# A change to a kernel

A Trainium2 kernel in raw Bass. Each change is traced through the code before it is run; then its result is given, and at the end why.

## The inputs

From the reference program:

~~~python
kernel_name = 'mk_prb_d1_jaxref_r4_4ffff2'
~~~

The reference program's inputs, by name, type and shape:

~~~text
L0_attn_x: float32 [16, 512, 256]
L0_attn_log_lambda: float32 [64]
L0_attn_B_w: float32 [64, 256]
L0_attn_C_w: float32 [256, 64]
L0_attn_D_skip: float32 [256]
L0_attn_ssm_norm_w: float32 [256]
L0_attn_ffn_norm_w: float32 [256]
L0_attn_w1: float32 [688, 256]
L0_attn_w2: float32 [256, 688]
L0_attn_w3: float32 [688, 256]
L0_ffn_gate_w: float32 [32, 256]
L0_ffn_gate_bias: float32 [32]
L0_ffn_w_gate: float32 [32, 128, 256]
L0_ffn_w_up: float32 [32, 128, 256]
L0_ffn_w_down: float32 [32, 256, 128]
L0_ffn_sh_gate: float32 [256, 256]
L0_ffn_sh_up: float32 [256, 256]
L0_ffn_sh_down: float32 [256, 256]
~~~

## The kernel

This version passes the check below. Parts that the changes do not touch are left out, as marked.

~~~python
from contextlib import ExitStack
import concourse.bass as bass
from concourse import mybir
P = 128
F32 = mybir.dt.float32
BF16 = mybir.dt.bfloat16
U32 = mybir.dt.uint32
ALU = mybir.AluOpType
ACT = mybir.ActivationFunctionType
AX_X = mybir.AxisListType.X
ds = bass.ds
D = 256
DC = D // P
N_STATE = 64
D_FF = 688
FT = -(-D_FF // P)
E = 32
# ... lines 18 to 28 left out
GT = 4
G = GT * P
class Steps:
    def __init__(self, eng, sem):
        self.eng, self.sem, self.n = eng, sem, 0
# ... lines 34 to 38 left out
def build(nc, x, log_lambda, BT, CT, D_skip, ssm_w, ssm_w_col, ffn_w_col, w13T, w2T, gateT, gate_bias, wexp,
          shguT, shdT, out):
    T = x.shape[0]
    NT = T // P
    GROUPS = T // G
    HALVES = 2
    HT = NT // HALVES
    HW = HT * E
    NTILE = HT * K + E
    PAIRS = NTILE // 2
    ALL = HALVES * PAIRS
# ... lines 50 to 55 left out
    FIRST = 9
    LATE = range(FIRST, GROUPS)
    QUARTER = HT // 4
    assert GROUPS == 16 and NT == 64 and CH == 8 and NTILE % 2 == 0
# ... lines 60 to 65 stand in the diff
            return ctx.enter_context(nc.sbuf_tensor(name, shape, dt))
        def sem(name):
            return ctx.enter_context(nc.semaphore(name))
        def sems(name, n):
            return [sem(f"{name}{j}") for j in range(n)]
        big = sb("big", [P, E * WEXP])
        AT_X = 11264
        AT_ROWS = AT_X + 4 * GT * D
        assert AT_ROWS + HT * ROW == E * WEXP
        xr = [big[:, AT_X + j * GT * D:AT_X + (j + 1) * GT * D].rearrange("p (t d) -> p t d", d=D) for j in range(4)]
        xe = sb("xe", [P, HT * ROW])
        rows_of = [big[:, AT_ROWS:].rearrange("p (t w) -> p t w", w=ROW), xe[:, :].rearrange("p (t w) -> p t w", w=ROW)]
        gathered_at = [xe[:, j * K * D:(j + 1) * K * D].rearrange("p (k d) -> p k d", d=D) for j in range(RING)]
        part_tile = [xe[:, (RING * K + j) * D:(RING * K + j + 1) * D] for j in range(RING)]
        w13 = sb("w13", [P, 2, DC, D_FF])
# ... lines 81 to 89 stand in the diff
        bias_row = sb("bias_row", [P, E])
        loglam = sb("loglam", [N_STATE, 1])
        lam = sb("lam", [N_STATE, 1])
        lam_b = sb("lam_b", [N_STATE, G])
        ident = sb("ident", [P, P])
        before = sb("before", [P, P], BF16)
        ones_bf = sb("ones_bf", [P, P], BF16)
        zeros_bf = sb("zeros_bf", [P, P], BF16)
        ln_eps = sb("ln_eps", [P, 1])
        rms_eps = sb("rms_eps", [P, 1])
        slots = sb("slots", [P, NT, K], U32)
        te_row = sb("te_row", [1, 2 * HALVES * NTILE], U32)
        te_u = sb("te_u", [P, 2, TE_C], U32)
        bn6 = sb("bn6", [P, 2, GT, 6])
        mv = sb("mv", [P, NT, 2])
        rstd = sb("rstd", [P, NT])
        nmr = sb("nmr", [P, NT])
        rinv = sb("rinv", [P, NT])
        ssz = sb("ssz", [P, GT])
        rz = sb("rz", [P, GT])
# ... lines 110 to 114 left out
        logits = scratch(NT * E)
        scores = scratch(NT * E)
        sc, work, sel, table, wt = (scratch(HW) for _ in range(5))
# ... lines 118 to 121 left out
        top_slots = scratch(HT * K)
        ne, ntf, endt, base, nt_f, ones_e, full_f, full, unused_f, unused_i = (scratch(E) for _ in range(10))
        nt_u, full_u, unused_u = nt_f.bitcast(U32), full_f.bitcast(U32), unused_i.bitcast(U32)
        in_part = nt_f
        den = scratch(HT)
# ... lines 127 to 131 left out
        pad_starts = [scratch(E).bitcast(U32) for _ in range(HALVES)]
        ssmw_row = wt[:, 0:D]
        hi01, lo01, hi23, lo23 = (work[:, k * HT * NG:(k + 1) * HT * NG] for k in range(4))
        gs, rank, beats = (sel[:, k * HT * NG:(k + 1) * HT * NG] for k in range(3))
        gs_tg, rank_tg, beats_tg = (a.rearrange("p (t g) -> p t g", g=NG) for a in (gs, rank, beats))
        def te(a):
# ... lines 138 to 144 stand in the diff
            at[0] += n
# ... lines 146 to 152 stand in the diff
        at_zT = at[0]
        zT = take(DC * G).rearrange("p (c n) -> p c n", c=DC)
        HR = 3
        h = [take(G) for _ in range(HR)]
        gate = [take(G) for _ in range(2)]
        part_early = [take(GT * D).rearrange("p (t d) -> p t d", d=D) for _ in range(2)]
# ... lines 159 to 165 stand in the diff
        eg = [take(2 * P).rearrange("p (s n) -> p s n", n=P) for _ in range(2)]
        assert at[0] <= at_zT
        at[0] = at_zT
        ey = [take(2 * D).rearrange("p (s d) -> p s d", d=D) for _ in range(RING)]
        wgu = [take(4 * INNER * 2).rearrange("p (s w) -> p s w", s=2) for _ in range(2)]
        eh = [take(2 * P).rearrange("p (s n) -> p s n", n=P) for _ in range(2)]
        xn_late = big[:, 0:GT * D].rearrange("p (t d) -> p t d", d=D)
        part_late = [big[:, (1 + j) * GT * D:(2 + j) * GT * D].rearrange("p (t d) -> p t d", d=D) for j in range(3)]
        ps = ctx.enter_context(nc.psum_tensor("ps", [P, 8, 512], F32))
        x_loaded = sems("x_loaded", 4)
        router_loaded = sem("router_loaded")
# ... lines 177 to 185 left out
        a0_xn_dve = sem("a0_xn_dve")
        a0_xn_act = sem("a0_xn_act")
# ... lines 188 to 194 stand in the diff
        scores_ready = sem("scores_ready")
        rms_x_ready = sem("rms_x_ready")
        bT_folded = sem("bT_folded")
# ... lines 198 to 203 left out
        padded = sems("padded", HALVES)
# ... lines 205 to 207 left out
        te_stored = sems("te_stored", HALVES)
        te_loaded = sem("te_loaded")
# ... lines 210 to 218 stand in the diff
        x_used = sem("x_used")
        rms_z_ready = sem("rms_z_ready")
# ... lines 221 to 223 left out
        gu_ready = sem("gu_ready")
        gate_ready = sem("gate_ready")
# ... lines 226 to 228 left out
        part_stored = sems("part_stored", 2)
        scattered = [sems(f"scattered{h_}_", 4) for h_ in range(HALVES)]
        wexp_loaded = sem("wexp_loaded")
        rows_loaded = sems("rows_loaded", RING)
# ... lines 233 to 239 left out
        ey_act = sem("ey_act")
        ey_dve = sem("ey_dve")
        ey_stored = sems("ey_stored", RING)
        gathered = sems("gathered", RING)
        part_loaded = sems("part_loaded", RING)
# ... lines 245 to 251 stand in the diff
        def group_rows(t, g):
            return t[g * G:(g + 1) * G, :].rearrange("(t p) d -> p t d", p=P)
# ... lines 254 to 264 left out
        def combine_after(n):
            return [i for i in range(HT) if PAIRS + 6 + i * 13 // 3 == n]
# ... lines 267 to 273 left out
        def _(sp):
            def load_x(n, g):
                sp.dma_start(xr[n % 4], group_rows(x, g)).then_inc(x_loaded[n % 4], 16)
            def load_x_a0(n):
                if n >= 4:
# ... lines 279 to 288 stand in the diff
                             (cT[:, :], CT), (ffnw_col[:, :], ffn_w_col),
                             (shgu[:, :, :, :], shguT), (w13[:, :, :, :], w13T),
                             (w2[:, 0:FT - 1, :], w2T[0:(FT - 1) * P, :].rearrange("(f p) d -> p f d", p=P)),
                             (w2[0:D_FF - (FT - 1) * P, FT - 1, :], w2T[(FT - 1) * P:, :]),
                             (shd[:, :, :], shdT)):
# ... lines 294 to 299 stand in the diff
                             .rearrange("(t p) w -> p t w", p=P),
                             pad_row.unsqueeze(1).to_broadcast([P, E, ROW])).then_inc(padded[half], 16)
# ... lines 302 to 307 left out
            def turn_tile_experts(half):
# ... lines 309 to 312 left out
                for k in range(2):
                    at_row = (k * HALVES + half) * NTILE
                    sp.dma_start(te_row[:, at_row:at_row + NTILE], te_dram[half, k:k + 1, 0:NTILE]
                                 ).then_inc(te_loaded, 16)
            def load_wexp(lo, hi):
                sp.dma_start(big[:, lo:hi], wexp[:, lo:hi]).then_inc(wexp_loaded, 16)
            def store_part(g):
                sp.wait_ge(part_ready, g + 1)
# ... lines 321 to 326 stand in the diff
                store_part(g)
                if g == 1:
                    turn_tile_experts(0)
                if g == 3:
                    store_padding(1, range(E))
                if g == 4:
# ... lines 333 to 339 left out
            sp.wait_ge(x_used, FIRST)
            load_wexp(AT_X, AT_ROWS)
            sp.wait_ge(xposed, FIRST)
# ... lines 343 to 345 left out
            store_part(FIRST - 1)
# ... lines 347 to 355 left out
            sp.wait_ge(zposed, FIRST)
            sp.wait_ge(gu_ready, CH * (FIRST - 1) + 2)
            sp.wait_ge(rms_z_ready, FIRST)
            for n in range(RING):
                load_rows(n)
            for par in range(2):
                sp.wait_ge(part_stored[par], 16 * len(range(par, FIRST, 2)))
            for n in range(ALL):
                sp.wait_ge(ey_act, n + 1)
                sp.wait_ge(ey_dve, n + 1)
# ... lines 366 to 368 left out
                if n + RING < ALL:
# ... lines 370 to 374 left out
            assert not combine_after(ALL - 2) and not combine_after(ALL - 1)
            sp.wait_ge(wgu_ready, ALL)
            for g in range(FIRST, FIRST + 4):
# ... lines 378 to 384 stand in the diff
                        sp.wait_ge(x_used, g + 1)
                        load_x(g + 4, g + 4)
            for t in range(GT):
                store_out((GROUPS - 1) * GT + t)
            for q in range(RING):
                sp.wait_ge(out_stored[q], 16 * (NT // RING))
        @block.gpsimd
        def _(pool):
            step = Steps(pool, pool_step)
            step.done(nc.gpsimd.memset(ident[:, :], 0.0))
# ... lines 395 to 398 left out
            nc.gpsimd.memset(rms_eps[:, :], RMS_EPS)
            step.wait()
            nc.gpsimd.affine_select(out=ident[:, :], in_=ident[:, :], compare_op=ALU.not_equal, fill=1.0, base=0,
# ... lines 402 to 409 left out
            nc.gpsimd.memset(restart_et.rearrange("p (e t) -> p e t", t=HT)[:, :, 0:1], 0.0
# ... lines 411 to 418 left out
            for half in range(HALVES):
# ... lines 420 to 422 left out
                for t in range(HT):
                    for k in range(K):
                        pool.indirect_dma_start(
                            out=sorted_rows[half],
                            out_offset=bass.IndirectOffsetOnAxis(ap=slots[:, half * HT + t, k:k + 1], axis=0),
                            in_=rows_of[half][:, t, :], in_offset=None).then_inc(scattered[half][t // QUARTER], 16)
            scattered_all(pool, 1)
            for half in range(HALVES):
                results_stored(pool, PAIRS * (half + 1))
                for i in range(half * HT, (half + 1) * HT):
# ... lines 433 to 437 left out
                            in_offset=bass.IndirectOffsetOnAxis(ap=slots[:, i, k:k + 1], axis=0)
                        ).then_inc(gathered[i % RING], 16)
# ... lines 440 to 446 stand in the diff
                nc.scalar.activation(rstd[:, g * GT:(g + 1) * GT], mv[:, g * GT:(g + 1) * GT, 1], ACT.Sqrt,
                                     bias=ln_eps[:, :]).then_inc(std_ready, 1)
            def a0_normalise(g):
                act.wait_ge(nmr_ready, g + 1)
                for t in range(GT // 2, GT):
                    i = g * GT + t
                    last = nc.scalar.activation(xn_a0(g)[:, t, :], xr[g % 4][:, t, :],
                                                ACT.Identity, bias=nmr[:, i:i + 1], scale=rstd[:, i:i + 1])
# ... lines 455 to 457 left out
            def a0_copy(g):
                act.wait_ge(a0_xposed, g + 1)
                for c in range(DC):
                    last = nc.scalar.activation(a0_xT[g % 2][:, c, :], ps[:, 2 * (g % 2) + c, :], ACT.Copy)
# ... lines 462 to 468 stand in the diff
                                     ).then_inc(logits_kept, 1)
            for g in range(-3, GROUPS):
                if 0 <= g + 2 < GROUPS:
                    a0_normalise(g + 2)
                if 0 <= g + 1 < GROUPS:
                    a0_copy(g + 1)
                if 0 <= g + 3 < GROUPS:
                    a0_std(g + 3)
                if g >= 0:
# ... lines 478 to 485 stand in the diff
                for c in range(DC):
                    last = nc.scalar.activation(xT[:, c, :], ps[:, c, :], ACT.Copy)
                last.then_inc(xT_ready, 1)
            def rms_z(n):
# ... lines 490 to 494 left out
                nc.scalar.activation(ssz[:, :], ssz[:, :], ACT.Sqrt, bias=rms_eps[:, :], scale=1.0 / D
                                     ).then_inc(rms_z_ready, 1)
            def zT_copy(n):
                act.wait_ge(zposed, n + 1)
                for c in range(DC):
                    last = nc.scalar.activation(zT[:, c, :], ps[:, c, :], ACT.Copy)
                last.then_inc(zT_ready, 1)
            def gate_tile(g, s):
# ... lines 503 to 507 left out
                nc.scalar.activation(gate[s % 2][0:m, :], ps[0:m, 2 + 2 * (s % 2), :], ACT.Silu
                                     ).then_inc(gate_ready, 1)
            def act_group(g, more):
                for s in range(CH):
                    gate_tile(g, s)
                    if more and s == 1:
                        xT_copy(g + 1)
                    if more and s == 5:
                        rms_z(g + 1)
                if more:
                    zT_copy(g + 1)
            xT_copy(0)
            act.wait_ge(consts_loaded, 16 * CONSTS)
            nc.scalar.activation(lam[:, :], loglam[:, :], ACT.Sigmoid).then_inc(lam_ready, 1)
            act.wait_ge(logits_kept, GROUPS)
            nc.scalar.activation(scores, logits, ACT.Sigmoid).then_inc(scores_ready, 1)
            rms_z(0)
            zT_copy(0)
            for g in range(FIRST):
                act_group(g, g + 1 < FIRST)
            regs = [[act.alloc_register(f"act_expert{j}_{k}") for k in range(4)] for j in range(3)]
            def load_experts(n):
                act.load(regs[n // 2 % 3], te_row[0:1, HALVES * NTILE + 2 * n:HALVES * NTILE + 2 * n + 4])
            def rT_copy(n):
                act.wait_ge(rposed, n + 1)
                nc.scalar.activation(rT[n % 2], ps[:, n % 2, :], ACT.Copy).then_inc(rT_ready, 1)
            def e_gate(n):
                act.wait_ge(egu_ready, n + 1)
                nc.scalar.activation(
                    eg[n % 2], ps[:, 2 + n % 2, :].rearrange("p (s u i) -> p s u i", s=2, u=2)[:, :, 0, :], ACT.Silu
                ).then_inc(eg_ready, 1)
            def e_out(n):
# ... lines 540 to 543 left out
                nc.scalar.activation(ey[n % RING][:, 0, :], ps[:, 4 + 2 * (n % 2), 0:D], ACT.Copy,
                                     scale=rows[n % RING][:, 0, ds(e + D, 1)]).then_inc(ey_act, 1)
            act.wait_ge(te_loaded, 16 * 2 * HALVES)
            for par in range(2):
                act.wait_ge(part_stored[par], 16 * len(range(par, FIRST, 2)))
            rT_copy(0)
            for n in range(ALL):
# ... lines 551 to 553 left out
                if n + 1 < ALL:
# ... lines 555 to 557 left out
            e_out(ALL - 1)
            act.wait_ge(ey_dve, ALL)
            xT_copy(FIRST)
            results_stored(act, ALL)
            rms_z(FIRST)
            zT_copy(FIRST)
            for g in LATE:
                act_group(g, g + 1 < GROUPS)
        @block.vector
        def _(dve):
            step = Steps(dve, dve_step)
            tt, tsc = nc.vector.tensor_tensor, nc.vector.tensor_scalar
            def do(ins):
                step.done(ins)
                step.wait()
            def a0_stats(g):
# ... lines 574 to 577 left out
                for t in range(GT):
                    last = nc.vector.bn_aggr(mv[:, g * GT + t, :], bn6[:, g % 2, t, :])
                do(last)
                dve.sem_inc(var_ready, 1)
            def normalise(dst, src, g, tiles):
                for t in range(tiles):
                    i = g * GT + t
                    last = tsc(dst[:, t, :], src[:, t, :], rstd[:, i:i + 1], nmr[:, i:i + 1], ALU.mult, ALU.add)
                return last
            def a0_normalise(g):
                of_g = slice(g * GT, (g + 1) * GT)
                dve.wait_ge(std_ready, g + 1)
                do(nc.vector.reciprocal(rstd[:, of_g], rstd[:, of_g]))
                do(nc.vector.scalar_tensor_tensor(nmr[:, of_g], mv[:, of_g, 0], -1.0, rstd[:, of_g],
                                                  ALU.mult, ALU.mult))
# ... lines 593 to 603 stand in the diff
                do(tt(te(sc), scores_of(half), bias_row[:, :].unsqueeze(1).to_broadcast([P, HT, E]), ALU.add))
                v = [sc.rearrange("p (n j) -> p n j", j=EG)[:, :, j] for j in range(EG)]
# ... lines 606 to 609 left out
            def r_groups():
# ... lines 611 to 614 left out
                do(tt(gs, gs, hi01, ALU.add))
# ... lines 616 to 618 left out
            def r_ranks(s):
                do(tt(beats_tg[:, :, 0:NG - s], gs_tg[:, :, 0:NG - s], gs_tg[:, :, s:NG], ALU.is_ge))
                do(tt(rank_tg[:, :, s:NG], rank_tg[:, :, s:NG], beats_tg[:, :, 0:NG - s], ALU.add))
                do(tt(rank_tg[:, :, 0:NG - s], rank_tg[:, :, 0:NG - s], beats_tg[:, :, 0:NG - s], ALU.subtract))
            def r_mask():
                do(tsc(beats, rank, float(TOP_GROUPS), None, ALU.is_lt))
                do(tt(masked.rearrange("p (n j) -> p n j", j=EG), sc.rearrange("p (n j) -> p n j", j=EG),
                      beats.unsqueeze(2).to_broadcast([P, HT * NG, EG]), ALU.mult))
# ... lines 627 to 634 left out
            def r_select():
                step.wait()
                tt(sel_et.rearrange("p (e t) -> p t e", t=HT), te(repl), te(masked), ALU.not_equal
# ... lines 638 to 650 left out
            def r_bases(half):
# ... lines 652 to 667 left out
                tsc(pad_starts[half], full, float(P), None, ALU.mult).then_inc(starts_ready, 1)
# ... lines 669 to 728 left out
                    r_bases(half)
            def a1_norm(g):
# ... lines 731 to 745 stand in the diff
                                                          rinv[:, n * GT + t:n * GT + t + 1],
                                                          skip_w[:, :], ALU.mult, ALU.mult)
                do(last)
                do(tt(z, z, xn_of(n), ALU.add))
                dve.wait_ge(y_ready, n + 1)
                for b in range(2):
                    last = tt(x1[:, 2 * b:2 * b + 2, :], z[:, 2 * b:2 * b + 2, :],
                              ps[:, b, :].rearrange("p (t d) -> p t d", d=D), ALU.add)
                last.then_inc(x1_ready, 1)
                dve.wait_ge(x1_ready, n + 1)
                dve.wait_ge(x_loaded[n % 4], 16 * ((GROUPS + n) // 4 + 1))
                if 2 <= n < FIRST:
                    dve.wait_ge(part_stored[n % 2], 16 * (n // 2))
                tt(part_of(n), x_of(n), x1, ALU.add).then_inc(x_used, 1)
            def make_z(n):
                dve.wait_ge(rms_z_ready, n + 1)
                do(nc.vector.reciprocal(rz[:, :], ssz[:, :]))
                for t in range(GT):
                    last = tsc(z[:, t, :], x1[:, t, :], rz[:, t:t + 1], None, ALU.mult)
                last.then_inc(z_ready, 1)
            def h_tile(g, s):
# ... lines 767 to 771 left out
                tt(h[c % HR][0:m, :], gate[s % 2][0:m, :], ps[0:m, 3 + 2 * (s % 2), :], ALU.mult).then_inc(h_made, 1)
            def finish_part(g):
                dve.wait_ge(down_done, CH * (g + 1))
                for b in range(2):
                    last = tt(part_of(g)[:, 2 * b:2 * b + 2, :], part_of(g)[:, 2 * b:2 * b + 2, :],
                              ps[:, 6 + b, :].rearrange("p (t d) -> p t d", d=D), ALU.add)
# ... lines 778 to 780 left out
            def combine(i):
                y = gathered_at[i % RING]
                dve.wait_ge(gathered[i % RING], 16 * K * (i // RING + 1))
                do(tt(y[:, 0:4, :], y[:, 0:4, :], y[:, 4:8, :], ALU.add))
                do(tt(y[:, 0:2, :], y[:, 0:2, :], y[:, 2:4, :], ALU.add))
                do(tt(y[:, 0, :], y[:, 0, :], y[:, 1, :], ALU.add))
# ... lines 787 to 791 left out
                tt(y[:, 0, :], y[:, 0, :], rest, ALU.add).then_inc(summed, 1)
            def dve_group(g, more):
                if more:
                    a1_norm(g + 1)
                for s in range(CH):
                    h_tile(g, s)
                    if g < FIRST:
                        route(g, s)
# ... lines 800 to 807 stand in the diff
                    if more and s == 6:
                        make_z(g + 1)
# ... lines 810 to 826 stand in the diff
            for c in range(DC):
                for m in range(2):
                    last = tsc(w13[:, m, c, :], w13[:, m, c, :], ffnw_col[:, c:c + 1], None, ALU.mult)
            last.then_inc(w13_folded, 1)
            make_x1(0)
            make_z(0)
            for g in range(FIRST):
                dve_group(g, g + 1 < FIRST)
            offsets = [[dve.alloc_register(f"dve_offset{j}_{k}") for k in range(4)] for j in range(3)]
            experts = [[dve.alloc_register(f"dve_expert{j}_{k}") for k in range(4)] for j in range(3)]
            def load_tables(n):
                dve.load(offsets[n // 2 % 3], te_row[0:1, 2 * n:2 * n + 4])
                dve.load(experts[n // 2 % 3], te_row[0:1, HALVES * NTILE + 2 * n:HALVES * NTILE + 2 * n + 4])
# ... lines 840 to 846 left out
            def e_hidden(n):
# ... lines 848 to 850 left out
                tt(eh[n % 2], eg[n % 2], ps[:, 2 + n % 2, :].rearrange("p (s u i) -> p s u i", s=2, u=2)[:, :, 1, :],
                   ALU.mult).then_inc(eh_ready, 1)
            def e_out(n):
# ... lines 854 to 857 left out
                tsc(ey[n % RING][:, 1, :], ps[:, 5 + 2 * (n % 2), 0:D], rows[n % RING][:, 1, ds(e + D, 1)], None,
                    ALU.mult).then_inc(ey_dve, 1)
            dve.wait_ge(te_loaded, 16 * 2 * HALVES)
            dve.wait_ge(wexp_loaded, 16 * WEXP_LOADS)
            for par in range(2):
                dve.wait_ge(part_stored[par], 16 * len(range(par, FIRST, 2)))
            load_tables(0)
            copy_weights(0)
            for n in range(ALL):
                if n + 1 < ALL:
# ... lines 868 to 873 left out
                for i in combine_after(n):
                    combine(i)
# ... lines 876 to 882 stand in the diff
            results_stored(dve, ALL)
            for g in LATE:
                dve_group(g, g + 1 < GROUPS)
            for t in range(GT):
                combine((GROUPS - 1) * GT + t)
        @block.tensor
        def _(pe):
            mm, tp = nc.tensor.matmul, nc.tensor.transpose
            def a0_transpose(g):
                pe.wait_ge(a0_xn_dve, g + 1)
                pe.wait_ge(a0_xn_act, g + 1)
                src = rows_of[g // 8][:, g % 8 * GT:(g % 8 + 1) * GT, 0:D]
                for c in range(DC):
                    for t in range(GT):
                        last = tp(ps[:, 2 * (g % 2) + c, t * P:(t + 1) * P], src[:, t, c * P:(c + 1) * P], ident[:, :])
                last.then_inc(a0_xposed, 1)
# ... lines 899 to 922 stand in the diff
                mm(ps[:, 2 + 2 * b, :], ones_bf[:, :], cols, start=True, stop=True)
                mm(ps[:, 3 + 2 * b, :], before[:, :], cols, start=True, stop=True).then_inc(ranks_ready, 1)
            def transpose_group(src, posed):
                for c in range(DC):
                    for t in range(GT):
                        last = tp(ps[:, c, t * P:(t + 1) * P], src[:, t, c * P:(c + 1) * P], ident[:, :])
                last.then_inc(posed, 1)
            def transpose_x(n):
                if n in LATE:
                    pe.wait_ge(xn_ready, n - FIRST + 1)
                transpose_group(xn_of(n), xposed)
# ... lines 934 to 951 stand in the diff
                    last = mm(ps[:, t // 2, (t % 2) * D:(t % 2 + 1) * D], hs[:, t * P:(t + 1) * P], cT[:, :],
                              start=True, stop=True)
                last.then_inc(y_ready, 1)
            def gu_product(g, s):
# ... lines 956 to 959 left out
                src = xT if s < 2 else zT
                w = shgu if s < 2 else w13
                lo = P * (s if s < 2 else s - 2)
                for u in range(2):
                    for c in range(DC):
                        last = mm(ps[0:m, 2 + 2 * (s % 2) + u, :], w[:, u, c, lo:lo + m], src[:, c, :],
                                  start=c == 0, stop=c == DC - 1)
                last.then_inc(gu_ready, 1)
            def down_product(g, s):
                c = CH * g + s
                pe.wait_ge(h_made, c + 1)
                if s == 0:
                    if g > 0:
                        pe.wait_ge(part_ready, g)
                    for b in range(2):
                        mm(ps[:, 6 + b, :], zeros_bf[:, :],
                           ident[:, :].bitcast(BF16).unsqueeze(1).to_broadcast([P, 2, 2 * P]), start=True, stop=False)
                m = f_rows(s)
                w = shd[:, s, :] if s < 2 else w2[0:m, s - 2, :]
                for t in range(GT):
                    last = mm(ps[:, 6 + t // 2, (t % 2) * D:(t % 2 + 1) * D], h[c % HR][0:m, t * P:(t + 1) * P], w,
                              start=False, stop=s == CH - 1 and t % 2 == 1)
                last.then_inc(down_done, 1)
            def pe_group(g, more):
                for s in range(CH):
# ... lines 985 to 987 left out
                        pe.wait_ge(zT_ready, g + 1)
                    gu_product(g, s)
# ... lines 990 to 1000 stand in the diff
                if more:
                    transpose_z(g + 1)
                down_product(g, CH - 1)
                if g in (0, 3):
                    pe.wait_ge(sel_et_ready, g // 3 + 1)
                    pe.wait_ge(h_made, CH * (g + 1))
                    rank_product(g // 3, 0)
# ... lines 1008 to 1021 stand in the diff
            def load_offsets(n):
                pe.load(regs[n // 2 % 3], te_row[0:1, 2 * n:2 * n + 4])
            def r_transpose(n):
                pe.wait_ge(rows_loaded[n % RING], 16 * (n // RING + 1))
                for s in range(2):
                    for c in range(DC):
                        j = 2 * s + c
                        last = tp(ps[:, n % 2, j * P:(j + 1) * P], rows[n % RING][:, s, c * P:(c + 1) * P], ident[:, :])
                last.then_inc(rposed, 1)
            def e_gu(n):
                pe.wait_ge(rT_ready, n + 1)
                pe.wait_ge(wgu_ready, n + 1)
                for s in range(2):
                    for u in range(2):
                        for c in range(DC):
                            at_w = (2 * c + u) * INNER
                            last = mm(ps[:, 2 + n % 2, (2 * s + u) * P:(2 * s + u + 1) * P],
                                      wgu[n % 2][:, s, at_w:at_w + INNER],
                                      rT[n % 2][:, (2 * s + c) * P:(2 * s + c + 1) * P],
                                      start=c == 0, stop=c == DC - 1)
                last.then_inc(egu_ready, 1)
            def e_down(n):
                if n >= 2:
                    pe.wait_ge(ey_act, n - 1)
                    pe.wait_ge(ey_dve, n - 1)
                pe.wait_ge(eh_ready, n + 1)
                for s in range(2):
                    at_w = pe.snap(regs[n // 2 % 3][2 * (n % 2) + s], min_val=0, max_val=(E - 1) * WEXP)
                    last = mm(ps[:, 4 + 2 * (n % 2) + s, 0:D], eh[n % 2][:, s, :], big[:, ds(at_w + 2 * D, D)],
                              start=True, stop=True)
                last.then_inc(ey_ready, 1)
            pe.wait_ge(te_loaded, 16 * 2 * HALVES)
            pe.wait_ge(zT_ready, FIRST)
            pe.wait_ge(part_ready, FIRST)
            r_transpose(0)
            pe.wait_ge(wexp_loaded, 16 * WEXP_LOADS)
            for n in range(ALL):
# ... lines 1059 to 1061 left out
                if n + 1 < ALL:
                    r_transpose(n + 1)
                if n >= 1:
# ... lines 1065 to 1072 stand in the diff
            pe.wait_ge(ey_dve, ALL)
            for g in LATE:
                pe_group(g, g + 1 < GROUPS)
def kernel(**inputs):
# ... lines 1077 to 1083 left out
    gu = gu.reshape(DC, P, E, 2 * INNER).transpose(1, 2, 0, 3).reshape(P, E, DC * 2 * INNER)
    wexp = np.concatenate([gu, a["f_w_down"].transpose(2, 0, 1)], axis=2).reshape(P, E * WEXP)
    arrays = {
        "x": a["x"].reshape(-1, D),
        "log_lambda": a["log_lambda"],
        "BT": split(a["B_w"].T),
        "CT": a["C_w"].T,
        "D_skip": a["D_skip"],
        "ssm_w": a["ssm_norm_w"],
        "ssm_w_col": a["ssm_norm_w"].reshape(DC, P).T,
        "ffn_w_col": a["ffn_norm_w"].reshape(DC, P).T,
        "w13T": np.stack([split(a["w1"].T), split(a["w3"].T)], axis=1),
        "w2T": a["w2"].T,
        "gateT": split(a["f_gate_w"].T),
# ... lines 1098 to 1104 left out
    args = [nc.dram_tensor(k, v.shape, mybir.dt.from_np(v.dtype), kind="ExternalInput").ap()
            for k, v in arrays.items()]
    out = nc.dram_tensor("out", arrays["in_x"].shape, F32, kind="ExternalOutput").ap()
# ... lines 1108 to 1110 left out
~~~

## The check

Each version is built for the chip and then run in the instruction-level simulator with its race detector on. The run must end, and the outputs must be finite and agree with the reference within bounds. A version can fail by a data race, a semaphore race, a deadlock, NaN or inf, wrong values, a read of memory that it has not written, or a refusal by the build. The simulator fills memory that was never written with NaN and refuses most reads of bytes that still belong to an earlier tile.

## Change 1, to the kernel above

~~~diff
--- before.py
+++ after.py
@@ -60,6 +60,8 @@
     sorted_rows = [nc.dram_tensor(f"sorted_rows{h_}", [SPAN, ROW], F32).ap() for h_ in range(HALVES)]
     results = [nc.dram_tensor(f"results{h_}", [NSLOT, D], F32).ap() for h_ in range(HALVES)]
     parts = nc.dram_tensor("parts", [T, D], F32).ap()
+    bu_dram = nc.dram_tensor("bu_dram", [GROUPS, N_STATE, G], F32).ap()
+    rinv_dram = nc.dram_tensor("rinv_dram", [NT, P], F32).ap()
     te_dram = nc.dram_tensor("te_dram", [HALVES, 2, P * TE_C], U32).ap()
     with ExitStack() as ctx:
         def sb(name, shape, dt=F32):
@@ -81,9 +83,8 @@
         w2 = sb("w2", [P, FT, D])
         shgu = sb("shgu", [P, 2, DC, SHARED])
         shd = sb("shd", [P, SHARED // P, D])
-        bT = sb("bT", [P, DC, N_STATE])
+        first_w = sb("first_w", [P, DC, N_STATE + E])
         cT = sb("cT", [N_STATE, D])
-        gT = sb("gT", [P, DC, E])
         skip_w = sb("skip_w", [P, D])
         ssmw_col = sb("ssmw_col", [P, DC])
         ffnw_col = sb("ffnw_col", [P, DC])
@@ -138,7 +139,7 @@
             return a.rearrange("p (t e) -> p t e", e=E)
         def scores_of(h):
             return te(scores)[:, h * HT:(h + 1) * HT, :]
-        ARENA = 9472
+        ARENA = 9728
         arena = sb("arena", [P, ARENA])
         at[0] = 0
         def take(n):
@@ -146,7 +147,7 @@
             assert at[0] <= ARENA
             return arena[:, at[0] - n:at[0]]
         xT = take(DC * G).rearrange("p (c n) -> p c n", c=DC)
-        bu = take(GT * N_STATE).rearrange("p (t n) -> p t n", n=N_STATE)
+        bu = take(G)[0:N_STATE, :]
         hs = take(G)[0:N_STATE, :]
         x1 = take(GT * D).rearrange("p (t d) -> p t d", d=D)
         z = take(GT * D).rearrange("p (t d) -> p t d", d=D)
@@ -159,7 +160,8 @@
         assert at[0] == ARENA
         at[0] = at_zT
         a0_xT = [take(DC * G).rearrange("p (c n) -> p c n", c=DC) for _ in range(2)]
-        a0_lT = [take(G)[0:E, :] for _ in range(2)]
+        a0_first = [take(G)[0:N_STATE + E, :] for _ in range(2)]
+        rinvT = take(P)[0:HT, :]
         at[0] = 0
         rows = [take(2 * ROW).rearrange("p (s w) -> p s w", w=ROW) for _ in range(RING)]
         rT = [take(2 * D) for _ in range(2)]
@@ -188,7 +190,13 @@
         a0_xposed = sem("a0_xposed")
         a0_xT_ready = sem("a0_xT_ready")
         a0_products_ready = sem("a0_products_ready")
-        a0_lT_ready = sem("a0_lT_ready")
+        a0_first_ready = sem("a0_first_ready")
+        bu_stored = sems("bu_stored", 2)
+        rinv_ready = sem("rinv_ready")
+        rinv_posed = sem("rinv_posed")
+        rinvT_ready = sem("rinvT_ready")
+        rinv_stored = sem("rinv_stored")
+        bu_loaded = sem("bu_loaded")
         a0_logits_ready = sem("a0_logits_ready")
         logits_kept = sem("logits_kept")
         ms_x_ready = sem("ms_x_ready")
@@ -210,9 +218,6 @@
         xn_ready = sem("xn_ready")
         xposed = sem("xposed")
         xT_ready = sem("xT_ready")
-        bu_ready = sem("bu_ready")
-        bu_scaled = sem("bu_scaled")
-        buT_ready = sem("buT_ready")
         hs_ready = sem("hs_ready")
         y_ready = sem("y_ready")
         x1_ready = sem("x1_ready")
@@ -245,7 +250,8 @@
         summed = sem("summed")
         out_stored = sems("out_stored", RING)
         block = ctx.enter_context(nc.Block())
-        CONSTS = 13
+        FIRSTS = 3
+        CONSTS = 11
         WEXP_LOADS = 1 + 1 + 4
         def f_rows(s):
             return P if s < CH - 1 else D_FF - (FT - 1) * P
@@ -279,10 +285,25 @@
                     sp.wait_ge(a0_xn_dve, n - 3)
                     sp.wait_ge(a0_xn_act, n - 3)
                 load_x(n, n % GROUPS)
+            def store_bu(g):
+                sp.wait_ge(a0_first_ready, g + 1)
+                sp.dma_start(bu_dram[g], a0_first[g % 2][0:N_STATE, :]).then_inc(bu_stored[g % 2], 16)
+            def store_rinv(half):
+                sp.wait_ge(rinvT_ready, half + 1)
+                sp.dma_start(rinv_dram[half * HT:(half + 1) * HT, :], rinvT).then_inc(rinv_stored, 16)
+            def load_bu(n):
+                sp.wait_ge(bu_stored[n % 2], 16 * (n // 2 + 1))
+                sp.wait_ge(rinv_stored, 16 * (n // 8 + 1))
+                if n:
+                    sp.wait_ge(y_ready, n)
+                sp.dma_start(bu, bu_dram[n]).then_inc(bu_loaded, 16)
+                sp.dma_start(hs, rinv_dram[n * GT:(n + 1) * GT, :].rearrange("t p -> (t p)").partition_broadcast(N_STATE)
+                             ).then_inc(bu_loaded, 16)
             for n in range(8):
                 load_x_a0(n)
-            for dst, src in ((bT[:, :, :], BT), (ssmw_col[:, :], ssm_w_col),
-                             (skip_w[:, :], D_skip.partition_broadcast(P)),
+                if n >= 5:
+                    store_bu(n - 5)
+            for dst, src in ((skip_w[:, :], D_skip.partition_broadcast(P)),
                              (ssmw_row, ssm_w.partition_broadcast(P)),
                              (loglam[:, :], log_lambda.rearrange("(n a) -> n a", a=1)),
                              (bias_row[:, :], gate_bias.partition_broadcast(P)),
@@ -294,6 +315,14 @@
                 sp.dma_start(dst, src).then_inc(consts_loaded, 16)
             for n in range(8, GROUPS + 4):
                 load_x_a0(n)
+                if n < GROUPS + 3:
+                    store_bu(n - 5)
+                if n == 14:
+                    store_rinv(0)
+            load_bu(0)
+            for g in range(GROUPS - 2, GROUPS):
+                store_bu(g)
+            store_rinv(1)
             sp.wait_ge(routing_consts_made, 1)
             for half in range(HALVES):
                 sp.dma_start(sorted_rows[half][HT * K * P:NSLOT, :]
@@ -321,6 +350,7 @@
                 sp.dma_start(group_rows(parts, g), part_of(g)).then_inc(part_stored[g % 2], 16)
             store_padding(0, range(E // 2))
             for g in range(FIRST - 1):
+                load_bu(g + 1)
                 if g + 4 < FIRST:
                     sp.wait_ge(x_used, g + 1)
                     load_x(g + 4, g + 4)
@@ -378,7 +408,12 @@
                 load_x(g, g)
             for i in range(HT, HT + GT):
                 load_part(i)
+            sp.wait_ge(ey_act, ALL)
+            sp.wait_ge(ey_dve, ALL)
+            load_bu(FIRST)
             for g in LATE:
+                if g + 1 < GROUPS:
+                    load_bu(g + 1)
                 for t in range(GT):
                     store_out((g - 1) * GT + t)
                     if t == 2 and g + 4 < GROUPS:
@@ -440,7 +475,9 @@
         @block.scalar
         def _(act):
             step = Steps(act, act_step)
-            act.dma_start(gT[:, :, :], gateT).then_inc(router_loaded, 16)
+            act.dma_start(first_w[:, :, N_STATE:], gateT).then_inc(router_loaded, 16)
+            act.dma_start(first_w[:, :, 0:N_STATE], BT).then_inc(router_loaded, 16)
+            act.dma_start(ssmw_col[:, :], ssm_w_col).then_inc(router_loaded, 16)
             act.wait_ge(consts_made, 1)
             def a0_std(g):
                 act.wait_ge(var_ready, g + 1)
@@ -462,7 +499,19 @@
                 last.then_inc(a0_xT_ready, 1)
             def a0_copy_products(g):
                 act.wait_ge(a0_products_ready, g + 1)
-                nc.scalar.activation(a0_lT[g % 2], ps[0:E, 4 + g % 2, :], ACT.Copy).then_inc(a0_lT_ready, 1)
+                if g >= 2:
+                    act.wait_ge(bu_stored[g % 2], 16 * (g // 2))
+                nc.scalar.activation(a0_first[g % 2], ps[0:N_STATE + E, 4 + g % 2, :], ACT.Copy
+                                     ).then_inc(a0_first_ready, 1)
+            def rms_x(half):
+                of = slice(half * HT, (half + 1) * HT)
+                act.wait_ge(ms_x_ready, half + 1)
+                nc.scalar.activation(rinv[:, of], rinv[:, of], ACT.Sqrt, bias=rms_eps[:, :]).then_inc(rms_x_ready, 1)
+            def copy_rinv(half):
+                act.wait_ge(rinv_posed, half + 1)
+                if half:
+                    act.wait_ge(rinv_stored, 16)
+                nc.scalar.activation(rinvT, ps[0:HT, 6, 2 * P:3 * P], ACT.Copy).then_inc(rinvT_ready, 1)
             def a0_keep_logits(g):
                 act.wait_ge(a0_logits_ready, g + 1)
                 nc.scalar.activation(logits[:, g * GT * E:(g + 1) * GT * E], ps[:, 6 + g % 2, 0:GT * E], ACT.Copy
@@ -478,8 +527,13 @@
                     a0_copy_products(g)
                 if g >= 1:
                     a0_keep_logits(g - 1)
-            act.wait_ge(ms_x_ready, 1)
-            nc.scalar.activation(rinv[:, :], rinv[:, :], ACT.Sqrt, bias=rms_eps[:, :]).then_inc(rms_x_ready, 1)
+                if g == 6:
+                    rms_x(0)
+                if g == 8:
+                    copy_rinv(0)
+                if g == GROUPS - 2:
+                    rms_x(1)
+            copy_rinv(1)
             a0_keep_logits(GROUPS - 1)
             def xT_copy(n):
                 act.wait_ge(xposed, n + 1)
@@ -593,11 +647,31 @@
                 dve.sem_inc(nmr_ready, 1)
                 normalise(rows_of[g // 8][:, g % 8 * GT:(g % 8 + 1) * GT, 0:D], xr[g % 4], g, GT // 2
                           ).then_inc(a0_xn_dve, 1)
+            def rms_x(half):
+                of = slice(half * HT, (half + 1) * HT)
+                do(tt(rinv[:, of], mv[:, of, 1], rstd[:, of], ALU.mult))
+                tt(rinv[:, of], rinv[:, of], rstd[:, of], ALU.mult).then_inc(ms_x_ready, 1)
+            def invert_rms_x(half):
+                of = slice(half * HT, (half + 1) * HT)
+                dve.wait_ge(rms_x_ready, half + 1)
+                nc.vector.reciprocal(rinv[:, of], rinv[:, of]).then_inc(rinv_ready, 1)
             for g in range(-4, GROUPS - 2):
                 if g + 2 >= 0:
                     a0_normalise(g + 2)
                 if g + 4 < GROUPS:
                     a0_stats(g + 4)
+                if g == -3:
+                    dve.wait_ge(router_loaded, 16 * FIRSTS)
+                    for c in range(DC):
+                        last = tsc(first_w[:, c, 0:N_STATE], first_w[:, c, 0:N_STATE], ssmw_col[:, c:c + 1], None,
+                                   ALU.mult)
+                    last.then_inc(bT_folded, 1)
+                if g == 5:
+                    rms_x(0)
+                if g == 6:
+                    invert_rms_x(0)
+            rms_x(1)
+            invert_rms_x(1)
             def r_pairs(half):
                 dve.wait_ge(scores_ready, 1)
                 dve.wait_ge(routing_consts_made, 1)
@@ -731,15 +805,10 @@
                 if g in LATE:
                     dve.wait_ge(x_loaded[g % 4], 16 * ((GROUPS + g) // 4 + 1))
                     normalise(xn_late, x_of(g), g, GT).then_inc(xn_ready, 1)
-            def bu_scale(n):
-                dve.wait_ge(bu_ready, n + 1)
-                tt(bu, ps[:, 0, 0:GT * N_STATE].rearrange("p (t n) -> p t n", n=N_STATE),
-                   rinv[:, n * GT:(n + 1) * GT].unsqueeze(2).to_broadcast([P, GT, N_STATE]), ALU.mult
-                   ).then_inc(bu_scaled, 1)
             def scan(n):
-                dve.wait_ge(buT_ready, n + 1)
-                nc.vector.tensor_tensor_scan(hs, lam_b[:, :], ps[0:N_STATE, 1, :], 0.0, ALU.mult, ALU.add
-                                             ).then_inc(hs_ready, 1)
+                dve.wait_ge(bu_loaded, 32 * (n + 1))
+                do(tt(bu, bu, hs, ALU.mult))
+                nc.vector.tensor_tensor_scan(hs, lam_b[:, :], bu, 0.0, ALU.mult, ALU.add).then_inc(hs_ready, 1)
             def make_x1(n):
                 for t in range(GT):
                     last = nc.vector.scalar_tensor_tensor(z[:, t, :], xn_of(n)[:, t, :],
@@ -800,8 +869,6 @@
                     elif s % 2 == 1:
                         combine((g - 1) * GT + s // 2)
                     if more and s == 2:
-                        bu_scale(g + 1)
-                    if more and s == 3:
                         scan(g + 1)
                     if more and s == 4:
                         make_x1(g + 1)
@@ -810,17 +877,10 @@
                 finish_part(g)
                 if g < FIRST:
                     route_late(g)
-            do(tt(rinv[:, :], mv[:, :, 1], rstd[:, :], ALU.mult))
-            tt(rinv[:, :], rinv[:, :], rstd[:, :], ALU.mult).then_inc(ms_x_ready, 1)
             dve.wait_ge(consts_loaded, 16 * CONSTS)
-            for c in range(DC):
-                last = tsc(bT[:, c, :], bT[:, c, :], ssmw_col[:, c:c + 1], None, ALU.mult)
-            last.then_inc(bT_folded, 1)
             do(nc.vector.memset(lam_b[:, :], 1.0))
             do(tt(skip_w[:, :], skip_w[:, :], ssmw_row, ALU.mult))
-            dve.wait_ge(rms_x_ready, 1)
-            do(nc.vector.reciprocal(rinv[:, :], rinv[:, :]))
-            bu_scale(0)
+            dve.wait_ge(rinv_ready, 2)
             dve.wait_ge(lam_ready, 1)
             do(tsc(lam_b[:, :], lam_b[:, :], lam[:, :], None, ALU.mult))
             scan(0)
@@ -876,7 +936,6 @@
             e_out(ALL - 1)
             dve.wait_ge(ey_act, ALL)
             a1_norm(FIRST)
-            bu_scale(FIRST)
             scan(FIRST)
             make_x1(FIRST)
             make_z(FIRST)
@@ -899,24 +958,35 @@
             def a0_router(g):
                 pe.wait_ge(a0_xT_ready, g + 1)
                 for c in range(DC):
-                    last = mm(ps[0:E, 4 + g % 2, :], gT[:, c, :], a0_xT[g % 2][:, c, :], start=c == 0, stop=c == DC - 1)
+                    last = mm(ps[0:N_STATE + E, 4 + g % 2, :], first_w[:, c, :], a0_xT[g % 2][:, c, :], start=c == 0, stop=c == DC - 1)
                 last.then_inc(a0_products_ready, 1)
             def a0_logits(g):
-                pe.wait_ge(a0_lT_ready, g + 1)
+                pe.wait_ge(a0_first_ready, g + 1)
+                if g == 8:
+                    pe.wait_ge(rinvT_ready, 1)
                 if g >= 2:
                     pe.wait_ge(logits_kept, g - 1)
                 for t in range(GT):
-                    last = tp(ps[:, 6 + g % 2, t * E:(t + 1) * E], a0_lT[g % 2][:, t * P:(t + 1) * P], ident[0:E, 0:E])
+                    last = tp(ps[:, 6 + g % 2, t * E:(t + 1) * E], a0_first[g % 2][N_STATE:, t * P:(t + 1) * P],
+                              ident[N_STATE:N_STATE + E, N_STATE:N_STATE + E])
                 last.then_inc(a0_logits_ready, 1)
             pe.wait_ge(consts_made, 1)
-            pe.wait_ge(router_loaded, 16)
+            def turn_rinv(half):
+                pe.wait_ge(rinv_ready, half + 1)
+                pe.wait_ge(logits_kept, 8 * half + 7)
+                tp(ps[0:HT, 6, 2 * P:3 * P], rinv[:, half * HT:(half + 1) * HT], ident[:, :]).then_inc(rinv_posed, 1)
+            pe.wait_ge(router_loaded, 16 * FIRSTS)
             a0_transpose(0)
+            pe.wait_ge(bT_folded, 1)
             for g in range(GROUPS):
                 if g + 1 < GROUPS:
                     a0_transpose(g + 1)
                 a0_router(g)
                 if g >= 1:
                     a0_logits(g - 1)
+                if g == 8:
+                    turn_rinv(0)
+            turn_rinv(1)
             a0_logits(GROUPS - 1)
             def rank_product(half, b):
                 cols = sel_et[:, 512 * b:512 * (b + 1)]
@@ -934,18 +1004,6 @@
             def transpose_z(n):
                 pe.wait_ge(z_ready, n + 1)
                 transpose_group(z, zposed)
-            def bu_product(n):
-                pe.wait_ge(xT_ready, n + 1)
-                for t in range(GT):
-                    for c in range(DC):
-                        last = mm(ps[:, 0, t * N_STATE:(t + 1) * N_STATE], xT[:, c, t * P:(t + 1) * P],
-                                  bT[:, c, :], start=c == 0, stop=c == DC - 1)
-                last.then_inc(bu_ready, 1)
-            def bu_transpose(n):
-                pe.wait_ge(bu_scaled, n + 1)
-                for t in range(GT):
-                    last = tp(ps[0:N_STATE, 1, t * P:(t + 1) * P], bu[:, t, :], ident[:, :])
-                last.then_inc(buT_ready, 1)
             def y_product(n):
                 pe.wait_ge(hs_ready, n + 1)
                 for t in range(GT):
@@ -990,11 +1048,8 @@
                     if more and s == 1:
                         pe.wait_ge(zT_ready, g + 1)
                         transpose_x(g + 1)
-                    if more and s == 2:
-                        bu_product(g + 1)
                     if more and s == 3:
-                        bu_transpose(g + 1)
-                    if more and s == 4:
+                        pe.wait_ge(xT_ready, g + 2)
                         y_product(g + 1)
                     if s >= 1:
                         down_product(g, s - 1)
@@ -1008,14 +1063,13 @@
                     rank_product(g // 3, 1)
             pe.wait_ge(a0_xT_ready, GROUPS)
             transpose_x(0)
-            pe.wait_ge(bT_folded, 1)
             pe.wait_ge(consts_loaded, 16 * CONSTS)
-            bu_product(0)
-            bu_transpose(0)
+            pe.wait_ge(xT_ready, 1)
             y_product(0)
             pe.wait_ge(w13_folded, 1)
             transpose_z(0)
             pe.wait_ge(logits_kept, GROUPS)
+            pe.wait_ge(rinvT_ready, 2)
             for g in range(FIRST):
                 pe_group(g, g + 1 < FIRST)
             regs = [[pe.alloc_register(f"offset{j}_{k}") for k in range(4)] for j in range(3)]
@@ -1065,8 +1119,7 @@
                     e_down(n - 1)
             e_down(ALL - 1)
             transpose_x(FIRST)
-            bu_product(FIRST)
-            bu_transpose(FIRST)
+            pe.wait_ge(xT_ready, FIRST + 1)
             y_product(FIRST)
             transpose_z(FIRST)
             pe.wait_ge(ey_act, ALL)
~~~

### Trace

1. The hunks, in order.
   - DRAM `bu_dram` and `rinv_dram` are added.
   - `bT` and `gT` merge into `first_w` [128, 2, 96].
   - ARENA goes from 9472 to 9728, and `bu` becomes 512 columns on 64 partitions.
   - `a0_first` replaces `a0_lT`, and `rinvT` is taken after it.
   - Semaphores are swapped: `bu_stored`, `rinv_ready`, `rinv_posed`, `rinvT_ready`, `rinv_stored` and `bu_loaded` come in, and the bu product semaphores go out.
   - CONSTS goes from 13 to 11, and FIRSTS is 3.
   - SP gains `store_bu`, `store_rinv` and `load_bu`.
   - ACT gains two loads, `rms_x` and `copy_rinv`.
   - DVE folds `first_w` early, halves the rinv work, and scans from SBUF.
   - PE computes 96 rows per group in banks 4 and 5, transposes from partition 64, adds `turn_rinv` in bank 6, and drops `bu_product` and `bu_transpose`.

2. Arena sum: xT 1024, bu 512, hs 512, x1 1024, z 1024 make at_zT = 4096. Then zT 1024, h 3 x 512, gate 2 x 512 and part_early 2 x 1024 add 5632. The total is 9728, so `assert at[0] == ARENA` holds. Relative to at_zT, the early view is a0_xT 0-2048, a0_first[0] 2048-2560, a0_first[1] 2560-3072 and rinvT 3072-3200. The main view is zT 0-1024, h[0] 1024-1536, h[1] 1536-2048, h[2] 2048-2560, gate[0] 2560-3072 and gate[1] 3072-3584. So h[2] lies on a0_first[0], gate[0] on a0_first[1], and gate[1] covers rinvT.

3. Are the new operands legal? The matmul writes 96 partitions of one bank from a [128, 96] stationary operand. The transpose reads partitions 64-95 with `ident[64:96, 64:96]`, whose diagonal is ones, so both operands start at partition 64. `first_w` is filled by two ACT loads. With `ssmw_col`, these give router_loaded = 48, the value of `16 * FIRSTS` on both DVE and PE. Two loads left the constant list, so 13 becomes 11. PE waits `bT_folded` before its first product. These close.

4. Bank 6 is shared by `a0_logits` and `turn_rinv`. At PE g = 8 the order is logits(7) in bank 7, then turn_rinv(0). That waits `logits_kept` >= 7, so group 6 has been read out. logits(8) waits `rinvT_ready` >= 1. The second turn waits `logits_kept` >= 15, which covers group 14. logits(15) uses bank 7, and PE waits `rinvT_ready` >= 2 before group 0 reaches bank 6. The bank closes.

5. Can phase A0 lock? DVE rms_x(0) runs at g = 5, after normalise(7), when tiles 0-31 have rstd. ACT's Sqrt is at its g = 6. DVE inverts at g = 6, after incrementing nmr_ready for group 8, which ACT needs. copy_products(6) needs bu_stored[0] = 48 from stores 0, 2 and 4. Store 4 is issued at SP n = 9, behind xn >= 6, which is already met. copy_products(15) needs store 13, issued at n = 18 behind xn >= 15. ACT normalises group 14 at its g = 12. It closes.

6. Is the scan input ordered? `load_bu(0)` needs bu_stored[0] >= 16 and rinv_stored >= 16. load_bu(n) waits `y_ready` >= n, so the scan and the PE reads of hs are over. DVE waits 32*(n+1), the total of both loads. The multiplication goes through `do` before the scan overwrites hs. Group 9 loads only after ey_act and ey_dve reach ALL, and group 15 needs bu_stored[1] = 128 and rinv_stored = 32. These values fit.

7. Who frees a0_first and rinvT for their next owners? At the end of A0, SP issues `load_bu(0)`, then store_bu(14) reading a0_first[0], store_bu(15) reading a0_first[1], and store_rinv(1) reading rinvT. Their completions make bu_stored[0] = 128, bu_stored[1] = 128 and rinv_stored = 32. On ACT the last printed waits are bu_stored[1] >= 112 in copy_products(15) and rinv_stored >= 16 in copy_rinv(1). Neither covers the last stores.

8. Following ACT to its next writes there: gate_tile(0, 0) writes gate[0] on 128 partitions, over a0_first[1]. gate_tile(0, 1) writes gate[1], over rinvT. Could a chain bring the completion in? PE before group 0 waits a0_xT_ready 16, xT_ready, consts_loaded 176, hs_ready, w13_folded, z_ready, logits_kept 16 and rinvT_ready 2. That last value says ACT wrote rinvT, not that the DMA has read it. DVE scan(0) waits bu_loaded 32, whose loads were issued before the three stores and waited only for the first values. The left-out lines of `gate_tile` are untouched, so they cannot name the new semaphores. On SP, load_bu(1) waits bu_stored[1] >= 16, rinv_stored >= 16 and y_ready >= 1. No chain reaches the completion of store_bu(15) or store_rinv(1). DVE's h_tile(0, 2) on h[2] against store_bu(14) is in the same state. By the Trainium skill's page on DMA, only the full completion increment tells that a transfer has landed, and issue on a queue orders nothing else. So DMA reads and engine writes of the same bytes are unordered.

9. A further place is SP before the loop: `store_padding(0, range(E // 2))` precedes load_bu(1). The starts of half 0 come from `r_bases`, which depends on the rank products. PE issues those after `h_made` >= 8. DVE needs bu_loaded 64 for scan(1) at s = 2 of group 0, before h tile 3. If the padding helper waits for `starts_ready`, SP, DVE and PE lock. Its body is left out, though its use of pad_starts makes that wait likely. This stop would come at s = 2, after gate[0] and gate[1] have been written.

10. Ranking: the missing order on gate[0] and gate[1] is shown by printed lines and is met at the first two gate tiles. The likely lock is met later and rests on an unseen line. The race is forecast as the first failure, with a hang as the main alternative.

Verdict before the run: it fails with a data race (chance of passing: 9 in 100).

### Result

The version failed with a data race.

~~~text
RaceCondition: Single-core race (core 0)
WRITE(arena) without proper synchronization with prior op READ(arena) that updates bu_stored1 to 128, but this WRITE only waited on bu_stored1 >= 112. The prior op is SDMA packets on HWDGE queue of SP (qSPDynamicHW) engines 0,1,2,3,4,5,6,7,8,9,10,11,12,13,14,15 (#49 on engine 0).
Prior Instruction I-152 :  SP DMACopy wait:S[a0_first_ready]>=16 out=[dt.float32@bu_dram_set+491520:[[512, 64], [1, 512]]] in=[dt.float32@arena_set+6656:[[9728, 64], [1, 512]]] queue=qSPDynamicHW mode=Copy oob_is_err=True cce_op=AluOpType.bypass single_packet=False ant_dge_precooked=False  update:S[bu_stored1]+=16
Current Instruction I-5970 : ACT Activation wait:S[gu_ready]>=1 out=[dt.float32@arena_set+6656:[[9728, 128], [1, 512]]] in=[dt.float32@ps_set+1024:[[4096, 128], [1, 512]], 0, 1, 0] func=ActivationFunctionType.Silu  update:S[gate_ready]++1
~~~

## Trying a fix

Steps 7 and 8: `store_bu(15)` brings `bu_stored1` to 128, while the ACT write of `gate[0]` at 6656 waited on 112. `gate[1]` and `h[2]` have the same gap. Final counts supply the order. Step 9's likely lock is removed by loading ahead of `store_padding`.

~~~diff
--- before.py
+++ after.py
@@ -349,7 +349,10 @@
                 sp.wait_ge(part_ready, g + 1)
                 sp.dma_start(group_rows(parts, g), part_of(g)).then_inc(part_stored[g % 2], 16)
+            load_bu(1)
+            load_bu(2)
             store_padding(0, range(E // 2))
             for g in range(FIRST - 1):
-                load_bu(g + 1)
+                if 0 < g < FIRST - 2:
+                    load_bu(g + 2)
                 if g + 4 < FIRST:
                     sp.wait_ge(x_used, g + 1)
@@ -578,4 +581,7 @@
             rms_z(0)
             zT_copy(0)
+            for par in range(2):
+                act.wait_ge(bu_stored[par], 16 * (GROUPS // 2))
+            act.wait_ge(rinv_stored, 16 * HALVES)
             for g in range(FIRST):
                 act_group(g, g + 1 < FIRST)
@@ -891,4 +897,5 @@
             make_x1(0)
             make_z(0)
+            dve.wait_ge(bu_stored[0], 16 * (GROUPS // 2))
             for g in range(FIRST):
                 dve_group(g, g + 1 < FIRST)
~~~

The waits for 128, 128 and 32 cover every store from `a0_first` and `rinvT`, all issued before group 0, so they cannot lock. Each early `load_bu(n)` still runs once for n = 1 to 8, and its `y_ready` wait is met in group n - 2, before SP needs that group's part. The remaining risk lies in left-out SP and routing lines, and in faults that the race hid in the late groups. Chance of passing: 77 in 100.

The patched version passed the check.

The run confirms that the final waits on ACT and DVE, with the earlier `load_bu` calls, let the version pass; it was not run on a chip. The patch cures the fault. ACT and DVE give up starting group 0 while the last stores are in flight. The `load_bu` hunk is not proven alone and rests on left-out `store_padding` lines. The forecast's "met in group n - 2" is false for n = 1: `y_product(0)` precedes group 0.

## Why change 1 failed

The deciding rule, from the message and the Trainium skill's page on DMA, is that an engine which reuses the bytes must be ordered after the store's read of them, and here the store's full completion increment would have shown that. Before the change no DMA read these columns: `a0_lT` was read by PE, whose semaphores ordered the reuse. On a chip nothing orders the pair either, so a late store could send gate values to `bu_dram`; how often is not run.

The trace in hindsight. The forecast was right, and by the real cause; steps 2 and 7 and the chains followed in step 8 decided it. The message's 6656 is 4096 + 2560. The clause of step 8 that issue on a queue orders nothing else is too wide: within one ring a later packet's write comes after an earlier packet's read. That does not order these writes, since no printed wait on ACT or DVE before them names a DMA issued after the three stores; `bu_loaded` at 64 is first waited on in `scan(1)`, after h tile 2.

The first run confirms one pair of step 8. The pairs `gate[1]` with `rinvT` and `h[2]` with `a0_first[0]` were not reported by any run, though the patched version's waits cover both. Step 8 leaned on the left-out body of `gate_tile`; the message shows its Silu waiting on `gu_ready`. Step 9's lock rested on a left-out helper body and was marked so; no run showed it. The patched version does not have it in that form, since `load_bu(1)` and `load_bu(2)` now come before `store_padding`.

To carry over. When a change adds DMA stores out of an arena that is later carved anew, compare the final value of each store's semaphore with the last wait on every engine that writes those columns next, or find a chain of waits that orders the write after the store's read; a reuse wait inside the loop stops one store short.
